# A change to a kernel

A Trainium2 kernel in raw Bass. Each change is traced through the code before it is run; then its result is given, and at the end why.

## The inputs

The reference program's inputs, by name, type and shape:

~~~text
x: float32 [2, 1024, 2048]
ctx_4096: float32 [2, 2048, 2048]
g_xattn: float32 [1]
g_ffn: float32 [1]
L0_xattn_x1_scale: float32 [1]
L0_xattn_x1_zp: float32 [1]
L0_xattn_x2_scale: float32 [1]
L0_xattn_x2_zp: float32 [1]
L0_ffn_U: float32 [2048, 512]
L0_ffn_S: float32 [512]
L0_ffn_V: float32 [2048, 512]
~~~

## The kernel

This version passes the check below. Parts that the changes do not touch are left out, as marked.

~~~python
import concourse.bass as bass
from concourse import mybir
from contextlib import ExitStack
def gated_block_program(nc, x, ctx_in, params, U_t, S, V, out):
    f32, bf16, f16 = mybir.dt.float32, mybir.dt.bfloat16, mybir.dt.float16
    i32, u8 = mybir.dt.int32, mybir.dt.uint8
    ALU, ACT, AX = mybir.AluOpType, mybir.ActivationFunctionType, mybir.AxisListType
    P = 128
    NB, SEQ, D = x.shape
    RANK = V.shape[1]
    KT = D // P
    RT = RANK // P
    W = 512
    HW = 1024
    NQ = D // W
    TB = SEQ // P
    NT = NB * TB
    CK = 2
    CQ = KT // CK
    CB = NQ * CQ
    R = 4
    G = 3
    NST = 10
    CG = 4
    GW = P // CG
    H_PE = (5, 6, 7)
    NU8 = 8
    EPS = 1e-5
    MAGIC = 1.5 * 2.0 ** 23
    XS = 2.0 ** 9
    WS = 2.0 ** 14
    HS = 2.0 ** -15
    x_rows = x.rearrange("b s d -> (b s) d")
    out_rows = out.rearrange("b s d -> (b s) d")
    ctx_k = ctx_in.rearrange("b (k p) n -> b p k n", p=P)
    V_k = V.rearrange("(k p) r -> p k r", p=P)
    U_r = U_t.rearrange("(r p) o -> p r o", p=P)
    es = ExitStack()
    with es:
        def sb(name, shape, dt):
            return es.enter_context(nc.sbuf_tensor(name, shape, dt))
        def sem(name):
            return es.enter_context(nc.semaphore(name))
        q2 = sb("q2", [P, NQ, KT, W], bf16)
        v_hl = sb("v_hl", [P, KT, 2, W], f16)
        u_hl = sb("u_hl", [P, NQ, RT, 2, W], f16)
        ring = sb("ring", [P, R, D], f32)
        corr = sb("corr", [P, D], f32)
        qn = sb("qn", [P, D], bf16)
        qT = sb("qT", [P, 2, KT, P], bf16)
        xn = sb("xn", [P, HW], f32)
        xs = sb("xs", [P, 2, 2, HW], f16)
        xT = sb("xT", [P, 2, 2, KT // 2, P], f16)
        hbuf = sb("hbuf", [P, 2, 2 * RT, P], f16)
        stage = sb("stage", [P, 2, CK, W], f32)
        u8r = sb("u8r", [P, NU8, CK * W], u8)
        ident_b = sb("ident_b", [P, P], bf16)
        ones_f = sb("ones_f", [P, P], f32)
        ones_b = sb("ones_b", [P, P], bf16)
        par = sb("par", [P, 6 + RT], f32)
        const = sb("const", [P, 24], f32)
        st1 = sb("st1", [P, NQ, 6], f32)
# ... lines 63 to 68 left out
        wsc = sb("wsc", [P, 4, 1 + NQ], f32)
        us_scale = sb("us_scale", [P, NQ, RT], f32)
        cy = sb("cy", [P, NQ], f32)
        bank = [es.enter_context(nc.psum_tensor(f"bank{i}", [P, W], f32)) for i in range(8)]
        hs, hT = hbuf[:, 0, :, :], hbuf[:, 1, :, :]
        x_u8 = qn[:, HW:D].bitcast(u8)
        s_all = corr[:, 3 * W:3 * W + RANK]
        v_raw = u_hl[:, :, :, :, :].rearrange("p n r a w -> p (n r) (a w)").bitcast(f32)
        junk = hT.rearrange("p k w -> p (k w)").bitcast(bf16)
        flat2 = lambda a: a.rearrange("p a w -> p (a w)")
        v_room = v_hl[:, :, :, :].rearrange("p k a w -> p k (a w)").bitcast(f32)
        q2_room = q2[:, :, :, :].rearrange("p n k w -> p n (k w)").bitcast(f32)\
            .rearrange("p n (s a w) -> p n s a w", s=4, a=CK)
        stages = [v_room[:, CK * i:CK * i + CK, :] for i in range(8)] + [stage[:, i, :, :] for i in range(2)]
        xT_q = lambda g: xT[:, g, :, :, :].rearrange("p a k w -> p (a k) w").bitcast(bf16)
        q_in = {0: qT[:, 1, :, :], 1: xT_q(0), 2: xT_q(1)}
        qT_of = lambda t: q_in[t] if t < G else qT[:, (t + 1) % 2, :, :]
        hT_of = lambda u: hT if u < NT - 1 else qT[:, 1, 0:2 * RT, :].bitcast(f16)
        u_homes = [(qn[:, :].bitcast(f32), flat2(qT[:, 1, :, :]).bitcast(f32)),
                   (flat2(v_raw[:, 3 * NQ:3 * NQ + 2, :]), flat2(v_raw[:, 3 * NQ + 2:KT, :])),
                   (flat2(stage[:, 0, :, :]), flat2(stage[:, 1, :, :])),
                   (flat2(u8r[:, 0:4, :]).bitcast(f32), flat2(u8r[:, 4:8, :]).bitcast(f32))]
        u_half = lambda n, i: u_homes[n][i]
        u_raw = lambda n, r: u_homes[n][r // 2][:, r % 2 * W:(r % 2 + 1) * W]
        (C_R1, C_R2, C_C1, C_C2, C_NC1, C_NC2, _, C_F2, C_TG1, C_TG2, C_AF1, C_AF2, C_A, C_AFF,
         C_SMAX, C_SMIN, C_TV, C_EPS, C_WARM) = [const[:, i:i + 1] for i in range(19)]
        C_R, C_C, C_NC, C_F, C_TG, C_AF = [const[:, i:i + 2] for i in range(0, 12, 2)]
        P_S1, P_S2, P_Z1, P_Z2 = [par[:, i:i + 1] for i in range(4)]
        P_S, P_Z, P_G, s_col = par[:, 0:2], par[:, 2:4], par[:, 4:6], par[:, 6:6 + RT]
        par_in = sem("par_in")
        x_in = [[sem(f"x_in{i}_{n}") for n in range(NQ)] for i in range(R)]
        s_in = sem("s_in")
        stage_in = [sem(f"stage_in{i}") for i in range(NST)]
# ... lines 102 to 106 left out
        hT_in = sem("hT_in")
        hT_written = sem("hT_written")
        hT_copied = sem("hT_copied")
        ident_free = sem("ident_free")
# ... lines 111 to 126 left out
        colsum_summed = sem("colsum_summed")
        corr_ready = sem("corr_ready")
# ... lines 129 to 151 left out
        y_done = sem("y_done")
# ... lines 153 to 162 left out
        MIXED = [(6, 0), (6, 1), (7, 0), (6, 2), (6, 3), (7, 1), (7, 2), (7, 3)]
        unit = lambda t, n: G * n + t if t < G else 6 * NQ + MIXED.index((t, n)) if t in (6, 7) else NQ * t + n
        part_count = lambda t, h=1: 2 * t + h + 1 if t < G else 2 * G + t - G + 1
        WHOLE = (27, 31)
        POOL_WHOLE = (1, 2, 3, 4, 5)
# ... lines 168 to 173 left out
        h_bank = lambda u: bank[3 + u % 2]
        h_dma = lambda u: u + 1 - sum(v <= u for v in H_PE)
        ident_h = ident_b[:, :].bitcast(f16)
# ... lines 177 to 179 left out
        KORD = [[12, 13, 14, 15, 8, 9, 10, 11], [0, 1, 2, 3, 4, 5, 6, 7]]
        VORD = [k // 2 for g in KORD for k in g[::2]]
        VP = KT // 2
        GROUPS = ((0, 1), (1, NQ + 1))
# ... lines 184 to 195 left out
        LANDED = {c: 16 * sum(SPOT[i][1] is SPOT[c][1] for i in range(c + 1)) for c in range(2 * CB)}
        NEXT = {SPOT[c][2]: c for c in range(CB, 2 * CB) if SPOT[c][2] is not None}
        block = es.enter_context(nc.Block())
        @block.gpsimd
        def _(pool):
            def op2(c):
                b, n, i = chunk(c)
                if c in POOL_WHOLE:
                    pool.wait_ge(SPOT[c][1], LANDED[c])
                    nc.gpsimd.tensor_scalar(u8r[:, c % NU8, :], flat2(SPOT[c][0]), C_R2, P_Z2, ALU.mult, ALU.add)\
                        .then_inc(ctx_u8_pool, 1)
                    pool.wait_ge(ctx_u8_pool, POOL_WHOLE.index(c) + 1)
                else:
                    pool.wait_ge(ctx_u8, act_u8(c))
                if c == 0:
                    pool.wait_ge(centre_ready, 1)
                if b > 0:
                    pool.wait_ge(s1_done, unit(TB * b - 1, n) + 1)
                nc.gpsimd.tensor_scalar(q2_chunk(c), u8r[:, c % NU8, :], C_NC2, 1.0, ALU.add, ALU.mult)\
                    .then_inc(q2_pool, 1)
            def pre_row(t):
                pool.wait_ge(q_u8, part_count(t))
                pool.wait_ge(row_ready, t + 1)
                nc.gpsimd.tensor_scalar(xt(t), xt(t), bvec[:, t % R, 1:2], 1.0, ALU.add, ALU.mult).then_inc(x1_row, 1)
            def pre(t, n):
                pool.wait_ge(x1_row, t + 1)
                pool.wait_ge(corr_ready, NQ * (t // TB) + n + 1)
                nc.gpsimd.tensor_tensor(xq(t, n), xq(t, n), corr[:, n * W:(n + 1) * W], ALU.add).then_inc(x1_pre, 1)
            nc.gpsimd.memset(ident_b[:, :], 0.0).then_inc(setup_ready, 1)
# ... lines 225 to 242 left out
            for t in range(G, NT):
# ... lines 244 to 246 left out
                if t == G:
                    pool.wait_ge(t_written, 2 * G)
                    nc.gpsimd.memset(ident_h, 0.0).then_inc(ident_free, 1)
                    pool.wait_ge(ident_free, 1)
                    nc.gpsimd.affine_select(out=ident_h, in_=ident_h, compare_op=ALU.not_equal, fill=1.0, base=0,
# ... lines 252 to 262 left out
        def _(sp):
            def load_x(t, n):
                if t >= R:
                    sp.wait_ge(y_stored[t % R][n], 16 * (t // R))
                sp.dma_start(xq(t, n), x_rows[t * P:(t + 1) * P, n * W:(n + 1) * W]).then_inc(x_in[t % R][n], 16)
            def load_chunk(c):
                b, n, i = chunk(c)
                if c >= NST and c - NST in WHOLE:
                    sp.wait_ge(ctx_u8_dve, WHOLE.index(c - NST) + 1)
                elif c >= NST and c - NST in POOL_WHOLE:
                    sp.wait_ge(ctx_u8_pool, POOL_WHOLE.index(c - NST) + 1)
                elif c >= NST:
                    sp.wait_ge(ctx_u8, act_u8(c - NST))
                sp.dma_start(SPOT[c][0], ctx_k[b, :, CK * i:CK * i + CK, n * W:(n + 1) * W]).then_inc(SPOT[c][1], 16)
            def load_v(j):
                sp.dma_start(v_raw[:, 2 * j:2 * j + 2, :], V_k[:, 2 * j:2 * j + 2, :]).then_inc(v_in[j], 16)
            def q_transpose(t):
                sp.wait_ge(qn_ready, part_count(t))
                if t > G:
                    sp.wait_ge(s1_done, S1_END(t - 2 if t > G + 1 else 0))
                sp.dma_start_transpose(qT_of(t), qn[:, :]).then_inc(qT_in, 16)
            def x_transpose_half(u, g):
                sp.wait_ge(xs_hi, 2 * u + g + 1)
                sp.wait_ge(xs_lo, 2 * u + g + 1)
                if u >= 1:
                    sp.wait_ge(mm3_half, 2 * (u - 1) + g + 1)
                else:
                    sp.wait_ge(s1_done, S1_END(G - 1))
                sp.dma_start_transpose(xT[:, g, :, :, :].rearrange("p a k w -> p (a k) w"),
                                       flat2(xs[:, g, :, :])).then_inc(xT_in[g], 16)
            def x_transpose(u):
                x_transpose_half(u, 0)
                x_transpose_half(u, 1)
            def h_transpose(u):
                sp.wait_ge(h_hi, u + 1)
                sp.wait_ge(h_lo, u + 1)
                if u == 0:
                    sp.wait_ge(sq_done, 16)
                if u == NT - 1:
                    sp.wait_ge(s1_done, S1_END(NT - 2))
                elif u >= 1:
                    sp.wait_ge(y_done, NQ * u)
                sp.dma_start_transpose(hT_of(u), hs.rearrange("p k w -> p (k w)")).then_inc(hT_in, 16)
            def store(u, n):
                sp.wait_ge(y_ready, NQ * u + n + 1)
                sp.dma_start(out_rows[u * P:(u + 1) * P, n * W:(n + 1) * W], xq(u, n)).then_inc(y_stored[u % R][n], 16)
            def turn(u, h=True, x=None, x_last=None):
                store(u, 0)
                store(u, 1)
                if x is not None:
                    x_transpose(x)
                if u + R < NT:
                    load_x(u + R, 0)
                store(u, 2)
                if h:
                    h_transpose(u + 1)
                if u + R < NT:
                    load_x(u + R, 1)
                store(u, 3)
                if x_last is not None:
                    x_transpose(x_last)
                if u + R < NT:
                    load_x(u + R, 2)
                    load_x(u + R, 3)
# ... lines 327 to 372 left out
            x_transpose(2)
            store(0, 0)
            h_transpose(1)
            store(0, 1)
            load_x(4, 0)
            load_x(4, 1)
            store(0, 2)
            store(0, 3)
            load_x(4, 2)
            load_x(4, 3)
            x_transpose(3)
            q_transpose(4)
            turn(1)
            q_transpose(5)
            turn(2)
            x_transpose(4)
            for n in range(NQ):
                store(3, n)
            q_transpose(6)
            for n in range(NQ):
                load_x(7, n)
            x_transpose_half(5, 0)
            x_transpose_half(5, 1)
            h_transpose(4)
            q_transpose(7)
            x_transpose(6)
            for n in range(NQ):
                store(4, n)
            load_x(8, 0)
            x_transpose_half(7, 0)
            load_x(8, 1)
            x_transpose_half(7, 1)
            load_x(8, 2)
            load_x(8, 3)
            turn(5, False)
            q_transpose(8)
            turn(6, False)
            q_transpose(9)
            turn(7, False)
            q_transpose(10)
            x_transpose(8)
            x_transpose(9)
            h_transpose(8)
            for u in range(TB, NT - 2):
                if u + 3 < NT:
                    q_transpose(u + 3)
                x_transpose(u + 2)
                turn(u)
            h_transpose(NT - 1)
            turn(NT - 2, False)
            turn(NT - 1, False)
            for i in range(R):
                for n in range(NQ):
                    sp.wait_ge(y_stored[i][n], 16 * (NT // R))
        @block.tensor
        def _(pe):
            def q_pieces(t, h):
                if t == 2:
                    pe.wait_ge(t_read, h + 1)
                pe.wait_ge(qn_ready, part_count(t, h))
                dst = bank[4 + 2 * (t % 2) + h][:, :].bitcast(bf16)
                for k in range(8):
                    mm = nc.tensor.transpose(dst[:, k * P:(k + 1) * P], qn[:, (8 * h + k) * P:(8 * h + k + 1) * P],
                                             ident_b[:, :])
                mm.then_inc(t_written, 1)
            def need_chunk(c):
                if on_dve(c):
                    pe.wait_ge(q2_dve, dve_count(c))
                else:
                    pe.wait_ge(q2_pool, pool_count(c))
            def colsum(b, n, k0=0, k1=KT):
                if k0 == 0 and b == 0 and n >= 2:
                    pe.wait_ge(corr_ready, n - 1)
                if k0 == 0 and b > 0:
                    if n < NQ - 1:
                        pe.wait_ge(x1_ready, S1_END(TB - 1))
                    else:
                        pe.wait_ge(h_hi, TB - 1)
                        pe.wait_ge(h_lo, TB - 1)
                for k in range(k0, k1):
                    if k % CK == 0:
                        need_chunk(CB * b + CQ * n + k // CK)
                    if b == 0:
                        mm = nc.tensor.matmul(colsum_bank(b, n)[:, :], ones_b[:, :], q2[:, n, k, :],
                                              start=(k == 0), stop=(k == KT - 1))
                    else:
                        g = k % CG * GW
                        mm = nc.tensor.matmul(colsum_bank(b, n)[g:g + GW, :], ones_b[:, g:g + GW], q2[:, n, k, :],
                                              start=(k < CG), stop=(k >= KT - CG), tile_position=(0, g))
                if k1 == KT:
                    mm.then_inc(colsum_done, 1)
            def colsum_total(n):
                pe.wait_ge(parts_ready, n + 1)
                nc.tensor.matmul(colsum_bank(1, n)[:, :], ones_f[:, :], corr[:, n * W:(n + 1) * W],
                                 start=True, stop=True).then_inc(colsum_summed, 1)
            def s1_part(t, n, k0=0, k1=KT):
                i = unit(t, n)
                if k0 == 0:
                    if t < G:
                        if n == 0:
                            pe.wait_ge(t_read, 2 * t + 1)
                        if n >= 2:
                            pe.wait_ge(x1_ready, unit(t, n - 2) + 1)
                    else:
                        if n == 0:
                            pe.wait_ge(qT_in, 16 * (t - G + 1))
                        if i < NQ * G + 3:
                            pe.wait_ge(x1_ready, unit(i - NQ * G, 2) + 1)
                        else:
                            pe.wait_ge(x1_ready, i - 2)
                        if t == TB and n == 0:
                            pe.wait_ge(corr_ready, 2 * NQ - 1)
                for k in range(k0, k1):
                    if t < G and n == 0 and k == KT // 2:
                        pe.wait_ge(t_read, 2 * t + 2)
                    mm = nc.tensor.matmul(unit_bank(t, n)[:, :], qT_of(t)[:, k, :], q2[:, n, k, :],
                                          start=(k == 0), stop=(k == KT - 1))
                if k1 == KT:
                    mm.then_inc(s1_done, 1)
            def s1(t):
                for n in range(NQ):
                    s1_part(t, n)
            def mm3(u):
                if u == 0:
                    pe.wait_ge(corr_ready, NQ - 1)
                elif u == 1:
                    pe.wait_ge(x1_ready, unit(0, NQ - 1) + 1)
                    pe.wait_ge(norm_ready, 1)
                else:
                    pe.wait_ge(h_hi, u - 1)
                    pe.wait_ge(h_lo, u - 1)
                if u - 2 in H_PE:
                    pe.wait_ge(hT_copied, H_PE.index(u - 2) + 1)
                if u == TB:
                    pe.wait_ge(corr_ready, 2 * NQ)
                for g in range(2):
                    pe.wait_ge(xT_in[g], 16 * (u + 1))
                    for a, k in enumerate(KORD[g]):
                        if u == 0 and a % 2 == 0:
                            pe.wait_ge(split_hi, VORD.index(k // 2) + 1)
                        for half in range(2):
                            nc.tensor.matmul(h_bank(u)[:, :], xT[:, g, half, k % 8, :], v_hl[:, k, 0, :],
                                             start=(g == 0 and a == 0 and half == 0), stop=False)
                    for a, k in enumerate(KORD[g]):
                        if u == 0 and a % 2 == 0:
                            pe.wait_ge(split_lo, VORD.index(k // 2) + 1)
                        mm = nc.tensor.matmul(h_bank(u)[:, :], xT[:, g, 0, k % 8, :], v_hl[:, k, 1, :],
                                              start=False, stop=(g == 1 and a == 7))
                    mm.then_inc(mm3_half, 1)
            def h_pieces(u):
                if u == H_PE[0]:
                    pe.wait_ge(ident_ready, 2)
                pe.wait_ge(h_hi, u + 1)
                pe.wait_ge(h_lo, u + 1)
                dst = h_bank(u)[:, :].bitcast(f16)
                for k in range(2 * RT):
                    mm = nc.tensor.transpose(dst[:, k * P:(k + 1) * P], hs[:, k, :], ident_h)
                mm.then_inc(hT_written, 1)
            def mm4(u):
                if u in H_PE:
                    pe.wait_ge(hT_copied, H_PE.index(u) + 1)
                else:
                    pe.wait_ge(hT_in, 16 * h_dma(u))
                for n in range(NQ):
                    i = NQ * u + n
                    if i < 2:
                        pe.wait_ge(x1_ready, unit(1 + i, NQ - 1) + 1)
                    elif i == 2:
                        pe.wait_ge(corr_ready, NQ)
                        pe.wait_ge(norm_ready, 2)
                    else:
                        pe.wait_ge(y_ready, i - 2)
                    if u == 0:
                        pe.wait_ge(split_hi, VP + RT * (n + 1))
                    if u == TB - 1 and n == 2:
                        for j in range(NQ - 1):
                            colsum_total(j)
                    t_hi, t_lo = hT_of(u)[:, 0:RT, :], hT_of(u)[:, RT:2 * RT, :]
                    for r in range(RT):
                        nc.tensor.matmul(y_bank(i)[:, :], t_hi[:, r, :], u_hl[:, n, r, 0, :], start=(r == 0), stop=False)
                        nc.tensor.matmul(y_bank(i)[:, :], t_lo[:, r, :], u_hl[:, n, r, 0, :], start=False, stop=False)
                    for r in range(RT):
                        if u == 0:
                            pe.wait_ge(split_lo, VP + RT * n + r + 1)
                        mm = nc.tensor.matmul(y_bank(i)[:, :], t_hi[:, r, :], u_hl[:, n, r, 1, :],
                                              start=False, stop=(r == RT - 1))
                    mm.then_inc(y_done, 1)
            def norm_sums(g):
                c0, c1 = 8 * g, 8 * g + 8
                pe.wait_ge(sq_done, c1)
                if g == 0:
                    pe.wait_ge(corr_ready, NQ - 1)
                    dst = bank[3][:, c0:c1]
                else:
                    pe.wait_ge(corr_ready, NQ)
                    dst = bank[7][:, c0:c1]
                nc.tensor.matmul(dst, ones_f[:, :], ssq[:, c0:c1], start=True, stop=True).then_inc(norm_sum, 1)
            pe.wait_ge(setup_ready, 4)
            pe.wait_ge(ident_ready, 1)
            colsum(0, 0, 0, CK)
            q_pieces(0, 0)
            q_pieces(0, 1)
# ... lines 575 to 590 left out
            for t in range(G):
                s1_part(t, 0, 7 * CK, KT)
            for n in range(1, NQ):
                for i in range(CQ):
                    colsum(0, n, CK * i, CK * i + CK)
                    for t in range(G if n < NQ - 1 else 1):
                        s1_part(t, n, CK * i, CK * i + CK)
            s1_part(1, NQ - 1)
            s1_part(2, NQ - 1, 0, 12)
            norm_sums(0)
            s1_part(2, NQ - 1, 12)
            s1(G)
            mm3(0)
            norm_sums(1)
            mm3(1)
            mm4(0)
            mm3(2)
            mm4(1)
            mm3(3)
            s1(4)
            mm4(2)
            s1(5)
            mm4(3)
            mm3(4)
            for i, (t, n) in enumerate(MIXED):
                if i == 2:
                    mm3(5)
                s1_part(t, n)
            mm4(4)
            h_pieces(5)
            mm3(6)
            mm4(5)
            h_pieces(6)
            mm3(7)
            mm4(6)
            h_pieces(7)
            for n in range(NQ - 1):
                colsum(1, n)
            mm4(7)
            colsum(1, NQ - 1)
            s1_part(8, 0)
            colsum_total(NQ - 1)
            for n in range(1, NQ):
                s1_part(8, n)
            s1(9)
            mm3(8)
            s1(10)
            for u in range(TB, NT - 1):
                mm3(u + 1)
                mm4(u)
                if u + 3 < NT:
                    s1(u + 3)
            mm4(NT - 1)
        @block.scalar
        def _(act):
            def op1(c):
                act.wait_ge(SPOT[c][1], LANDED[c])
                if c >= NU8 and c < CB or c >= CB + NU8:
                    if on_dve(c - NU8):
                        act.wait_ge(q2_dve, dve_count(c - NU8))
                    else:
                        act.wait_ge(q2_pool, pool_count(c - NU8))
                nc.scalar.activation(u8r[:, c % NU8, :], flat2(SPOT[c][0]), ACT.Identity,
                                     bias=P_Z2, scale=C_R2).then_inc(ctx_u8, 1)
            def refill(c):
                b, n, i = chunk(c)
                if SPOT[c][2] is not None:
                    act.wait_ge(ctx_u8, act_u8(SPOT[c][2]))
                act.dma_start(SPOT[c][0], ctx_k[b, :, CK * i:CK * i + CK, n * W:(n + 1) * W]).then_inc(SPOT[c][1], 16)
            def stream(a, b):
                for i in range(a, b):
                    op1(CB + i)
                    if CB + i in NEXT:
                        refill(NEXT[CB + i])
            def op2(t):
                if t < G:
                    for h in range(2):
                        act.wait_ge(q_u8, part_count(t, h))
                        if h == 1:
                            act.wait_ge(qn_ready, part_count(t, 0))
                        nc.scalar.activation(qn[:, h * HW:(h + 1) * HW], x_u8[:, h * HW:(h + 1) * HW], ACT.Identity,
                                             bias=C_NC1, accum_out=r1p[:, t % R, h:h + 1]).then_inc(qn_ready, 1)
                else:
                    act.wait_ge(q_u8, part_count(t))
                    if t >= R:
                        act.wait_ge(row_ready, t - R + 1)
                    nc.scalar.activation(qn[:, :], x_u8, ACT.Identity, bias=C_NC1,
                                         accum_out=r1p[:, t % R, 0:1]).then_inc(qn_ready, 1)
            def qT_half(t, h):
                act.wait_ge(t_written, 2 * t + h + 1)
                nc.scalar.activation(qT_of(t)[:, 8 * h:8 * h + 8, :].rearrange("p k w -> p (k w)"),
                                     bank[4 + 2 * (t % 2) + h][:, :].bitcast(bf16), ACT.Copy).then_inc(t_read, 1)
            def root1(t):
                act.wait_ge(var1_ready, t + 1)
                nc.scalar.activation(ln1[:, t % 2, 3:4], ln1[:, t % 2, 1:2], ACT.Sqrt, bias=C_EPS).then_inc(root1_ready, 1)
            def root2(u):
                act.wait_ge(var2_ready, u + 1)
                nc.scalar.activation(ln2[:, u % 2, 3:4], ln2[:, u % 2, 1:2], ACT.Sqrt, bias=C_EPS).then_inc(root2_ready, 1)
            def weight_root(g):
                w0, w1 = GROUPS[g]
                act.wait_ge(norm_total, g + 1)
                nc.scalar.activation(wsc[:, 1, w0:w1], wsc[:, 0, w0:w1], ACT.Sqrt).then_inc(norm_root, 1)
            def x_hi_half(u, g):
                scale, bias = ln2[:, u % 2, 8:9], ln2[:, u % 2, 9:10]
                act.wait_ge(ln2_ready, u + 1)
                if u > 0:
                    act.wait_ge(xT_in[g], 16 * u)
                nc.scalar.activation(xs[:, g, 0, :], xhalf(u, g), ACT.Identity, bias=bias, scale=scale).then_inc(xs_hi, 1)
            def x_hi(u):
                x_hi_half(u, 0)
                x_hi_half(u, 1)
            def hid_hi(u):
                act.wait_ge(mm3_half, 2 * u + 2)
                if u - 1 in H_PE:
                    act.wait_ge(hT_written, H_PE.index(u - 1) + 1)
                elif u > 0:
                    act.wait_ge(hT_in, 16 * h_dma(u - 1))
                else:
                    act.wait_ge(s1_done, S1_END(G - 1))
                nc.scalar.activation(hs[:, 0:RT, :].rearrange("p k w -> p (k w)"), h_bank(u)[:, :], ACT.Copy, scale=HS)\
                    .then_inc(h_hi, 1)
            def hT_copy(u):
                act.wait_ge(hT_written, H_PE.index(u) + 1)
                act.wait_ge(y_done, NQ * u)
                nc.scalar.activation(hT[:, :, :].rearrange("p k w -> p (k w)"), h_bank(u)[:, :].bitcast(f16), ACT.Copy)\
                    .then_inc(hT_copied, 1)
            def column_parts(n):
                act.wait_ge(colsum_done, NQ + n + 1)
                act.wait_ge(x1_pre, unit(TB - 1, n) + 1)
                nc.scalar.activation(corr[:, n * W:(n + 1) * W], colsum_bank(1, n)[:, :], ACT.Copy,
                                     scale=1.0 / GW).then_inc(parts_ready, 1)
            def column_correction(b, n):
                if b > 0:
                    act.wait_ge(colsum_summed, n + 1)
                else:
                    act.wait_ge(colsum_done, n + 1)
                    if n == 0:
                        act.wait_ge(const_ready, 1)
                    elif n == NQ - 1:
                        act.wait_ge(smax_ready, 1)
                nc.scalar.activation(corr[:, n * W:(n + 1) * W], colsum_bank(b, n)[:, :], ACT.Identity,
                                     bias=C_AFF, scale=C_AF1).then_inc(corr_ready, 1)
            squares = [0]
            def square(i, src):
                if squares[0]:
                    act.wait_ge(sq_done, squares[0])
                squares[0] += 1
                nc.scalar.activation(junk, src, ACT.Square, accum_out=ssq[:, i:i + 1]).then_inc(sq_done, 1)
            def v_square(j):
                act.wait_ge(v_in[j], 16)
                square(j, v_raw[:, 2 * j:2 * j + 2, :].rearrange("p k w -> p (k w)"))
            def u_squares(n):
                act.wait_ge(u_in[n], 32)
                for i in range(2):
                    square(8 + 2 * n + i, u_half(n, i))
            def v_high(i):
                act.wait_ge(norm_ready, 1)
                k = slice(2 * VORD[i], 2 * VORD[i] + 2)
                if i == 0:
                    act.wait_ge(ctx_u8, act_u8(CB - 1))
                    act.wait_ge(ctx_u8_dve, len(WHOLE))
                    act.wait_ge(ctx_u8_pool, len(POOL_WHOLE))
                nc.scalar.activation(v_hl[:, k, 0, :], v_raw[:, k, :], ACT.Copy, scale=wsc[:, 3, 0:1])\
                    .then_inc(split_hi, 1)
            def u_high(n):
                act.wait_ge(norm_ready, 2)
                act.wait_ge(split_lo, VP + RT * (0, 0, 0, 2)[n])
                for r in range(RT):
                    nc.scalar.activation(u_hl[:, n, r, 0, :], u_raw(n, r), ACT.Copy, scale=us_scale[:, n, r:r + 1])\
                        .then_inc(split_hi, 1)
# ... lines 761 to 829 left out
            root2(3)
            x_hi(3)
            hid_hi(2)
            root1(4)
            op2(4)
            act.wait_ge(split_lo, VP + RT * NQ)
            refill(CB)
            refill(CB + 1)
            stream(0, 2)
            root1(5)
            op2(5)
            root2(4)
            x_hi(4)
            stream(2, 4)
            hid_hi(3)
            root2(5)
            root1(6)
            x_hi_half(5, 0)
            op2(6)
            x_hi_half(5, 1)
            stream(4, 6)
            hid_hi(4)
            root1(7)
            op2(7)
            stream(6, 8)
            hid_hi(5)
            stream(8, 11)
            root2(6)
            x_hi(6)
            stream(11, 13)
            act.wait_ge(s1_done, S1_END(TB - 1))
            for i in range(16, 20):
                refill(CB + i)
            root2(7)
            x_hi(7)
            stream(13, 16)
            hT_copy(5)
            stream(16, 20)
            hid_hi(6)
            stream(20, 26)
            hT_copy(6)
            stream(26, 28)
            root1(8)
            stream(28, 30)
            op2(8)
            hid_hi(7)
            stream(30, 32)
            hT_copy(7)
            root1(9)
            for n in range(NQ - 1):
                column_parts(n)
            for n in range(NQ - 1):
                column_correction(1, n)
            op2(9)
            column_parts(3)
            column_correction(1, 3)
            root1(10)
            op2(10)
            root2(8)
            x_hi(8)
            root2(9)
            x_hi(9)
            hid_hi(8)
            for u in range(TB, NT - 1):
                if u + 2 < NT:
                    root2(u + 2)
                    x_hi(u + 2)
                if u + 3 < NT:
                    root1(u + 3)
                    op2(u + 3)
                hid_hi(u + 1)
        @block.vector
        def _(dve):
            ts, stt, tt = nc.vector.tensor_scalar, nc.vector.scalar_tensor_tensor, nc.vector.tensor_tensor
            smalls = [0]
            def step(ins):
                smalls[0] += 1
                ins.then_inc(small, 1)
                dve.wait_ge(small, smalls[0])
            def early(ins):
                smalls[0] += 1
                ins.then_inc(small, 1)
            def ratios():
                dve.wait_ge(par_in, 16)
                nc.vector.reciprocal(C_R, P_S).then_inc(ratio_ready, 1)
                dve.wait_ge(ratio_ready, 1)
                step(ts(C_C, P_Z, 0.0, 255.0, ALU.max, ALU.min))
                step(ts(C_C, C_C, MAGIC, None, ALU.add))
                step(ts(C_C, C_C, MAGIC, None, ALU.subtract))
                ts(C_NC, C_C, -1.0, None, ALU.mult).then_inc(centre_ready, 1)
                dve.wait_ge(centre_ready, 1)
            def constants():
                step(tt(C_F, P_Z, C_C, ALU.subtract))
                dve.wait_ge(tanh_ready, 1)
                step(ts(C_A, C_TG1, P_S1, P_S2, ALU.mult, ALU.mult))
                step(ts(C_AF, C_F, C_A, -1.0, ALU.mult, ALU.mult))
                ts(C_AFF, C_AF1, -float(D), C_F2, ALU.mult, ALU.mult).then_inc(const_ready, 1)
                dve.wait_ge(const_ready, 1)
            def largest_s():
                dve.wait_ge(s_in, 16)
                step(nc.vector.tensor_reduce(C_SMAX, s_all, AX.X, ALU.max))
                step(nc.vector.tensor_reduce(C_SMIN, s_all, AX.X, ALU.min))
                ts(C_SMAX, C_SMIN, -1.0, C_SMAX, ALU.mult, ALU.max).then_inc(smax_ready, 1)
                dve.wait_ge(smax_ready, 1)
            def sums1(t):
                for n in range(NQ):
                    dve.wait_ge(x_in[t % R][n], 16 * (t // R + 1))
                    ins = nc.vector.bn_stats(st1[:, n, :], xq(t, n))
                ins.then_inc(st_done, 1)
            def variance1(t):
                mean, var, neg, _, half_var = [ln1[:, t % 2, i:i + 1] for i in range(5)]
                dve.wait_ge(st_done, t + 1)
                nc.vector.bn_aggr(ln1[:, t % 2, 0:2], st1[:, :, :]).then_inc(var1_ready, 1)
                dve.wait_ge(var1_ready, t + 1)
                early(ts(neg, mean, -1.0, None, ALU.mult))
                early(ts(half_var, var, EPS, -0.5, ALU.add, ALU.mult))
            def quantise(t):
                neg, root, half_var, y, ratio, a, scale, bias = [ln1[:, t % 2, i:i + 1] for i in range(2, 10)]
                dve.wait_ge(root1_ready, t + 1)
                step(nc.vector.reciprocal(y, root))
                early(ts(ratio, y, C_R1, None, ALU.mult))
                step(ts(a, half_var, y, y, ALU.mult, ALU.mult))
                step(ts(scale, a, 1.5, ratio, ALU.add, ALU.mult))
                step(ts(bias, neg, scale, P_Z1, ALU.mult, ALU.add))
                if 0 < t <= G:
                    dve.wait_ge(t_written, 2 * t)
                elif t > G:
                    dve.wait_ge(qT_in, 16 * (t - G))
                if t == R:
                    dve.wait_ge(split_lo, VP + RT)
                if t < G:
                    for h in range(2):
                        ts(x_u8[:, h * HW:(h + 1) * HW], ring[:, t % R, h * HW:(h + 1) * HW], scale, bias,
                           ALU.mult, ALU.add).then_inc(q_u8, 1)
                else:
                    ts(x_u8, xt(t), scale, bias, ALU.mult, ALU.add).then_inc(q_u8, 1)
            def row_correction(t):
                dve.wait_ge(qn_ready, part_count(t))
                if t >= R:
                    dve.wait_ge(x1_row, t - R + 1)
                if t < G:
                    ins = ts(bvec[:, t % R, 1:2], r1p[:, t % R, 0:1], r1p[:, t % R, 1:2], C_AF2, ALU.add, ALU.mult)
                else:
                    ins = ts(bvec[:, t % R, 1:2], r1p[:, t % R, 0:1], C_AF2, None, ALU.mult)
                ins.then_inc(row_ready, 1)
            def op2(c):
                if c in WHOLE:
                    dve.wait_ge(SPOT[c][1], LANDED[c])
                    if c >= NU8:
                        dve.wait_ge(q2_dve, dve_count(c - NU8))
                    ts(u8r[:, c % NU8, :], flat2(SPOT[c][0]), C_R2, P_Z2, ALU.mult, ALU.add).then_inc(ctx_u8_dve, 1)
                    dve.wait_ge(ctx_u8_dve, WHOLE.index(c) + 1)
                else:
                    dve.wait_ge(ctx_u8, act_u8(c))
                ts(q2_chunk(c), u8r[:, c % NU8, :], C_NC2, None, ALU.add).then_inc(q2_dve, 1)
            def x1_unit(t, n):
                i = unit(t, n)
                dve.wait_ge(x1_pre, i + 1)
                dve.wait_ge(s1_done, i + 1)
                stt(xq(t, n), unit_bank(t, n)[:, :], C_A, xq(t, n), ALU.mult, ALU.add).then_inc(x1_ready, 1)
                dve.wait_ge(x1_ready, i + 1)
                nc.vector.bn_stats(st2[:, t % R, n, :], xq(t, n)).then_inc(st2_ready, 1)
            def x1_units(t, ns):
                for n in ns:
                    x1_unit(t, n)
            def variance2(u):
                mean, var, neg, _, half_var = [ln2[:, u % 2, i:i + 1] for i in range(5)]
                dve.wait_ge(st2_ready, S1_END(u))
                if u >= 2:
                    dve.wait_ge(xs_hi, 2 * (u - 1))
                nc.vector.bn_aggr(ln2[:, u % 2, 0:2], st2[:, u % R, :, :]).then_inc(var2_ready, 1)
                dve.wait_ge(var2_ready, u + 1)
                early(ts(neg, mean, -1.0, None, ALU.mult))
                early(ts(half_var, var, EPS, -0.5, ALU.add, ALU.mult))
            def scale2(u):
                neg, root, half_var, y, scaled, a, scale, bias = [ln2[:, u % 2, i:i + 1] for i in range(2, 10)]
                dve.wait_ge(root2_ready, u + 1)
                step(nc.vector.reciprocal(y, root))
                early(ts(scaled, y, XS, None, ALU.mult))
                step(ts(a, half_var, y, y, ALU.mult, ALU.mult))
                step(ts(scale, a, 1.5, scaled, ALU.add, ALU.mult))
                ts(bias, neg, scale, None, ALU.mult).then_inc(ln2_ready, 1)
            def stats2(u):
                variance2(u)
                scale2(u)
            def x_lo_half(u, g):
                mean, scale = ln2[:, u % 2, 0:1], ln2[:, u % 2, 8:9]
                if 2 * u + g > 0:
                    dve.wait_ge(xs_lo, 2 * u + g)
                ts(xn[:, :], xhalf(u, g), mean, scale, ALU.subtract, ALU.mult).then_inc(xn_ready, 1)
                dve.wait_ge(xn_ready, 2 * u + g + 1)
                dve.wait_ge(xs_hi, 2 * u + g + 1)
                tt(xs[:, g, 1, :], xn[:, :], xs[:, g, 0, :], ALU.subtract).then_inc(xs_lo, 1)
            def x_lo(u):
                x_lo_half(u, 0)
                x_lo_half(u, 1)
            def hid_lo(u):
                dve.wait_ge(h_hi, u + 1)
                flat = lambda a: a.rearrange("p k w -> p (k w)")
                stt(flat(hs[:, RT:2 * RT, :]), h_bank(u)[:, :], HS, flat(hs[:, 0:RT, :]), ALU.mult, ALU.subtract)\
                    .then_inc(h_lo, 1)
            def y_unit(u, n):
                i = NQ * u + n
                dve.wait_ge(y_done, i + 1)
                stt(xq(u, n), y_bank(i)[:, :], cy[:, n:n + 1], xq(u, n), ALU.mult, ALU.add).then_inc(y_ready, 1)
            def y_units(u):
                for n in range(NQ):
                    y_unit(u, n)
            def norm_sum_up(g):
                w0, w1 = GROUPS[g]
                dve.wait_ge(norm_sum, g + 1)
                if g == 0:
                    sums = bank[3][:, 0:8]
                else:
                    sums = bank[7][:, 8:16].rearrange("p (n a) -> p n a", a=2)
                nc.vector.tensor_reduce(wsc[:, 0, w0:w1], sums, AX.X, ALU.add).then_inc(norm_total, 1)
            def norm(g):
                w0, w1 = GROUPS[g]
                root, power, scale = [wsc[:, i, w0:w1] for i in range(1, 4)]
                dve.wait_ge(norm_root, g + 1)
                step(ts(root, root, C_SMAX if g else 1.0, 1e-30, ALU.mult, ALU.max))
                step(ts(power.bitcast(i32), root.bitcast(i32), 0x7F800000, None, ALU.bitwise_and))
                step(nc.vector.reciprocal(scale, power))
                step(ts(scale, scale, WS, None, ALU.mult))
                if g == 0:
                    step(ts(C_TV, power, 1.0 / (XS * HS * WS * WS), None, ALU.mult))
                    ts(C_TV, C_TV, C_TG2, None, ALU.mult).then_inc(norm_ready, 1)
                else:
# ... lines 1058 to 1062 left out
            def v_low(i):
                k = slice(2 * VORD[i], 2 * VORD[i] + 2)
                dve.wait_ge(split_hi, i + 1)
                stt(v_hl[:, k, 1, :], v_raw[:, k, :], wsc[:, 3, 0:1], v_hl[:, k, 0, :], ALU.mult, ALU.subtract)\
                    .then_inc(split_lo, 1)
            def u_low(n):
                for r in range(RT):
                    dve.wait_ge(split_hi, VP + RT * n + r + 1)
                    stt(u_hl[:, n, r, 1, :], u_raw(n, r), us_scale[:, n, r:r + 1], u_hl[:, n, r, 0, :],
                        ALU.mult, ALU.subtract).then_inc(split_lo, 1)
            ratios()
            sums1(0)
# ... lines 1075 to 1168 left out
            y_unit(3, 0)
            quantise(6)
            y_unit(3, 1)
            y_unit(3, 2)
            y_unit(3, 3)
            row_correction(6)
            x_lo(5)
            hid_lo(4)
            sums1(7)
            variance1(7)
            quantise(7)
            x1_units(6, (0, 1))
            row_correction(7)
            hid_lo(5)
            x1_unit(7, 0)
            x1_units(6, (2, 3))
            stats2(6)
            x_lo_half(6, 0)
            x1_unit(7, 1)
            x_lo_half(6, 1)
            x1_units(7, (2, 3))
            stats2(7)
            y_unit(4, 0)
            x_lo_half(7, 0)
            y_unit(4, 1)
            x_lo_half(7, 1)
            y_unit(4, 2)
            y_unit(4, 3)
            y_unit(5, 0)
            hid_lo(6)
            y_unit(5, 1)
            sums1(8)
            variance1(8)
            y_unit(5, 2)
            y_unit(5, 3)
            quantise(8)
            hid_lo(7)
            row_correction(8)
            y_unit(6, 0)
            y_unit(6, 1)
            sums1(9)
            variance1(9)
            y_unit(6, 2)
            y_unit(6, 3)
            quantise(9)
            y_unit(7, 0)
            y_unit(7, 1)
            row_correction(9)
            sums1(10)
            y_unit(7, 2)
            y_unit(7, 3)
            variance1(10)
            quantise(10)
            x1_unit(8, 0)
            row_correction(10)
            x1_units(8, (1, 2, 3))
            stats2(8)
            x_lo(8)
            x1_units(9, range(NQ))
            stats2(9)
            x_lo(9)
            hid_lo(8)
            x1_units(10, (0, 1))
            sums1(11)
            x1_unit(10, 2)
            for u in range(TB, NT):
                if u + 2 < NT:
                    x1_unit(u + 2, 3)
                    stats2(u + 2)
                    if u + 3 < NT:
                        variance1(u + 3)
                        quantise(u + 3)
                    x_lo(u + 2)
                    if u + 3 < NT:
                        row_correction(u + 3)
                if u + 1 < NT:
                    hid_lo(u + 1)
                y_units(u)
                if u + 3 < NT:
                    x1_units(u + 3, (0, 1))
                    if u + 4 < NT:
                        sums1(u + 4)
                    x1_unit(u + 3, 2)
_SCALARS = ['L0_xattn_x1_scale', 'L0_xattn_x2_scale', 'L0_xattn_x1_zp', 'L0_xattn_x2_zp', 'g_xattn', 'g_ffn']
_OUTS = [((2, 1024, 2048), 'float32')]
def kernel(**inputs):
# ... lines 1255 to 1260 left out
    S = _np.asarray(inputs['L0_ffn_S'])
# ... lines 1262 to 1264 left out
    for name, a in (('x', inputs['x']), ('ctx_4096', inputs['ctx_4096']), ('params', params),
# ... lines 1266 to 1268 left out
        args.append(nc.dram_tensor(f"in_{name}_dram", a.shape, _mybir.dt.from_np(a.dtype), kind="ExternalInput").ap())
    for i, (shape, dtype) in enumerate(_OUTS):
        dt = _mybir.dt.from_np(_np.dtype(dtype))
        args.append(nc.dram_tensor(f"out_{i}_dram", shape, dt, kind="ExternalOutput").ap())
# ... lines 1273 to 1276 left out
~~~

## The check

Each version is built for the chip and then run in the instruction-level simulator with its race detector on. The run must end, and the outputs must be finite and agree with the reference within bounds. A version can fail by a data race, a semaphore race, a deadlock, NaN or inf, wrong values, a read of memory that it has not written, or a refusal by the build. The simulator fills memory that was never written with NaN and refuses most reads of bytes that still belong to an earlier tile.

## Change 1, to the kernel above

~~~diff
--- before.py
+++ after.py
@@ -30,6 +30,7 @@
     XS = 2.0 ** 9
     WS = 2.0 ** 14
     HS = 2.0 ** -15
+    TOTALS = {6: (0, 1), 7: (2, 3)}
     x_rows = x.rearrange("b s d -> (b s) d")
     out_rows = out.rearrange("b s d -> (b s) d")
     ctx_k = ctx_in.rearrange("b (k p) n -> b p k n", p=P)
@@ -83,7 +84,7 @@
         xT_q = lambda g: xT[:, g, :, :, :].rearrange("p a k w -> p (a k) w").bitcast(bf16)
         q_in = {0: qT[:, 1, :, :], 1: xT_q(0), 2: xT_q(1)}
         qT_of = lambda t: q_in[t] if t < G else qT[:, (t + 1) % 2, :, :]
-        hT_of = lambda u: hT if u < NT - 1 else qT[:, 1, 0:2 * RT, :].bitcast(f16)
+        hT_of = lambda u: hs if u == H_PE[0] else hT if u < NT - 1 else qT[:, 1, 0:2 * RT, :].bitcast(f16)
         u_homes = [(qn[:, :].bitcast(f32), flat2(qT[:, 1, :, :]).bitcast(f32)),
                    (flat2(v_raw[:, 3 * NQ:3 * NQ + 2, :]), flat2(v_raw[:, 3 * NQ + 2:KT, :])),
                    (flat2(stage[:, 0, :, :]), flat2(stage[:, 1, :, :])),
@@ -396,16 +397,11 @@
             h_transpose(4)
             q_transpose(7)
             x_transpose(6)
-            for n in range(NQ):
-                store(4, n)
-            load_x(8, 0)
+            turn(4, False)
+            turn(5, False)
             x_transpose_half(7, 0)
-            load_x(8, 1)
+            q_transpose(8)
             x_transpose_half(7, 1)
-            load_x(8, 2)
-            load_x(8, 3)
-            turn(5, False)
-            q_transpose(8)
             turn(6, False)
             q_transpose(9)
             turn(7, False)
@@ -480,8 +476,8 @@
                             pe.wait_ge(x1_ready, unit(i - NQ * G, 2) + 1)
                         else:
                             pe.wait_ge(x1_ready, i - 2)
-                        if t == TB and n == 0:
-                            pe.wait_ge(corr_ready, 2 * NQ - 1)
+                        if t == TB and n < 3:
+                            pe.wait_ge(corr_ready, NQ + n + 1)
                 for k in range(k0, k1):
                     if t < G and n == 0 and k == KT // 2:
                         pe.wait_ge(t_read, 2 * t + 2)
@@ -544,8 +540,8 @@
                         pe.wait_ge(y_ready, i - 2)
                     if u == 0:
                         pe.wait_ge(split_hi, VP + RT * (n + 1))
-                    if u == TB - 1 and n == 2:
-                        for j in range(NQ - 1):
+                    if u in TOTALS and n == 2:
+                        for j in TOTALS[u]:
                             colsum_total(j)
                     t_hi, t_lo = hT_of(u)[:, 0:RT, :], hT_of(u)[:, RT:2 * RT, :]
                     for r in range(RT):
@@ -615,23 +611,22 @@
             for i, (t, n) in enumerate(MIXED):
                 if i == 2:
                     mm3(5)
+                elif i == 3:
+                    h_pieces(5)
                 s1_part(t, n)
             mm4(4)
-            h_pieces(5)
+            mm4(5)
             mm3(6)
-            mm4(5)
+            colsum(1, 0)
             h_pieces(6)
+            colsum(1, 1)
+            mm4(6)
             mm3(7)
-            mm4(6)
+            colsum(1, 2)
             h_pieces(7)
-            for n in range(NQ - 1):
-                colsum(1, n)
+            colsum(1, 3)
             mm4(7)
-            colsum(1, NQ - 1)
-            s1_part(8, 0)
-            colsum_total(NQ - 1)
-            for n in range(1, NQ):
-                s1_part(8, n)
+            s1(8)
             s1(9)
             mm3(8)
             s1(10)
@@ -707,12 +702,15 @@
                     act.wait_ge(hT_in, 16 * h_dma(u - 1))
                 else:
                     act.wait_ge(s1_done, S1_END(G - 1))
+                if u == H_PE[1]:
+                    act.wait_ge(y_done, NQ * u)
                 nc.scalar.activation(hs[:, 0:RT, :].rearrange("p k w -> p (k w)"), h_bank(u)[:, :], ACT.Copy, scale=HS)\
                     .then_inc(h_hi, 1)
             def hT_copy(u):
                 act.wait_ge(hT_written, H_PE.index(u) + 1)
-                act.wait_ge(y_done, NQ * u)
-                nc.scalar.activation(hT[:, :, :].rearrange("p k w -> p (k w)"), h_bank(u)[:, :].bitcast(f16), ACT.Copy)\
+                if u != H_PE[0]:
+                    act.wait_ge(y_done, NQ * u)
+                nc.scalar.activation(hT_of(u).rearrange("p k w -> p (k w)"), h_bank(u)[:, :].bitcast(f16), ACT.Copy)\
                     .then_inc(hT_copied, 1)
             def column_parts(n):
                 act.wait_ge(colsum_done, NQ + n + 1)
@@ -853,6 +851,7 @@
             op2(7)
             stream(6, 8)
             hid_hi(5)
+            hT_copy(5)
             stream(8, 11)
             root2(6)
             x_hi(6)
@@ -861,27 +860,28 @@
             for i in range(16, 20):
                 refill(CB + i)
             root2(7)
-            x_hi(7)
+            x_hi_half(7, 0)
             stream(13, 16)
-            hT_copy(5)
-            stream(16, 20)
+            x_hi_half(7, 1)
+            stream(16, 22)
+            root1(8)
+            stream(22, 24)
+            op2(8)
+            stream(24, 26)
             hid_hi(6)
-            stream(20, 26)
             hT_copy(6)
-            stream(26, 28)
-            root1(8)
-            stream(28, 30)
-            op2(8)
+            column_parts(0)
+            column_parts(1)
+            root1(9)
+            stream(26, 32)
+            column_correction(1, 0)
+            column_correction(1, 1)
+            op2(9)
             hid_hi(7)
-            stream(30, 32)
             hT_copy(7)
-            root1(9)
-            for n in range(NQ - 1):
-                column_parts(n)
-            for n in range(NQ - 1):
-                column_correction(1, n)
-            op2(9)
+            column_parts(2)
             column_parts(3)
+            column_correction(1, 2)
             column_correction(1, 3)
             root1(10)
             op2(10)
@@ -1191,34 +1191,34 @@
             y_unit(4, 0)
             x_lo_half(7, 0)
             y_unit(4, 1)
-            x_lo_half(7, 1)
             y_unit(4, 2)
             y_unit(4, 3)
             y_unit(5, 0)
-            hid_lo(6)
+            x_lo_half(7, 1)
             y_unit(5, 1)
+            y_unit(5, 2)
+            y_unit(5, 3)
             sums1(8)
             variance1(8)
-            y_unit(5, 2)
-            y_unit(5, 3)
             quantise(8)
-            hid_lo(7)
+            hid_lo(6)
             row_correction(8)
+            sums1(9)
+            variance1(9)
             y_unit(6, 0)
             y_unit(6, 1)
-            sums1(9)
-            variance1(9)
+            quantise(9)
             y_unit(6, 2)
             y_unit(6, 3)
-            quantise(9)
+            row_correction(9)
+            hid_lo(7)
+            sums1(10)
             y_unit(7, 0)
+            variance1(10)
             y_unit(7, 1)
-            row_correction(9)
-            sums1(10)
+            quantise(10)
             y_unit(7, 2)
             y_unit(7, 3)
-            variance1(10)
-            quantise(10)
             x1_unit(8, 0)
             row_correction(10)
             x1_units(8, (1, 2, 3))
~~~

### Trace

1. Hunks in order.
 - `TOTALS`: a new dict, used only in `mm4`.
 - `hT_of`: u=5 now lives in `hs`, i.e. `hbuf[:, 0]`.
 - Sync queue: `turn(4, False)` and `turn(5, False)` move ahead of `x_transpose_half(7, ·)`; `q_transpose(8)` moves between its halves.
 - `s1_part`: at t=8 a single wait `corr_ready` 7 becomes waits 5, 6, 7 for n=0, 1, 2.
 - `mm4`: `colsum_total(0), (1)` move to u=6, and `(2), (3)` go to u=7.
 - Tensor order: `h_pieces(5)` enters the MIXED loop, `mm4(5)` precedes `mm3(6)`, and the `colsum(1, n)` calls are spread out.
 - `hid_hi(6)` gains `y_done` 24; `hT_copy(5)` drops its `y_done` wait and writes `hs`.
 - Scalar and vector streams are reordered.

2. Sizes: D=2048 gives NQ=4, KT=16, TB=8, NT=16, CB=32. The RT=4 shape makes `hs` [128, 8, 128] f16, and one bank bitcast to f16 holds 1024 elements. `hT_copy` therefore moves 1024 to 1024. It is a ScalarE read of PSUM and a write to SBUF, which is legal.

3. Can `hT_copy(5)` overwrite `hs` while it is still read? `hid_lo(5)` reads the high half and writes the low half; `h_pieces(5)` waits `h_hi` 6 and `h_lo` 6. Its last transpose raises `hT_written` to 1, and matmuls complete in program order by the Trainium skill's TensorE page. `hT_copy(5)` waits `hT_written` 1. The earlier DMA read of `hs` by `h_transpose(4)` ended before `hid_hi(5)`, which waits `hT_in` 16*h_dma(4) = 80. That closes the write.

4. Who reads `hs` afterwards? `mm4(5)` waits `hT_copied` 1 and reads `hT_of(5)` = `hs`. The next writer, `hid_hi(6)`, has `act.wait_ge(y_done, NQ * u)` = 24, so all of `mm4(0..5)` has finished. `hid_lo(6)` follows `h_hi` 7. `h_transpose(5)` is never issued, so `hT_of(5)` has no DMA writer.

5. `hT` for u=6: `hT_copy(6)` keeps `y_done` 24; the last reader was `mm4(4)`, whose increments end at 20. `hT_copy(7)` waits `y_done` 28, after `mm4(6)`. `h_transpose(8)` waits `y_done` 32. Closed.

6. Banks 3 and 4. `h_bank(5)` is bank 4; `mm3(7)` waits `hT_copied` 1, so the copy out of bank 4 precedes it. `mm3(6)` in bank 3 waits `h_hi` 5 and `h_lo` 5, the readers of `mm3(4)`. `colsum(1, 3)` waits for `h_hi` 7 and `h_lo` 7, which points at bank 3; bank 3 also holds `h_pieces(6)`, read by `hT_copy(6)`. On the tensor queue `colsum(1, 3)` follows `mm4(6)`, which waits `hT_copied` 2. `mm3(8)` waits `corr_ready` 8 and `hT_copied` 2. `mm3(9)` waits `hT_copied` 3. Closed.

7. Does h_pieces(5) inside MIXED deadlock? It needs `hid_hi(5)` (ACT, after `op2(7)` and `stream(6, 8)`) and `hid_lo(5)` (DVE, after `x1_units(6, (0, 1))` and `row_correction(7)`). Units (6,0) and (6,1) are MIXED indices 0 and 1, and (7,0) is index 2, all issued before it. `x1_unit(7, 0)` comes after `hid_lo(5)`. `stats2(6)` needs `root2(6)`, which is after `hT_copy(5)` and `stream(8, 11)`; that stream needs the b=1 chunks 0 to 2, gated for n=0 by `s1_done` 27, already issued. No cycle there.

8. `mm4(5)` before `mm3(6)`: i=20..23 wait `y_ready` 18..21. DVE gives `y_unit(4, ·)` after `x_lo_half(7, 0)`, which needs `x_hi_half(7, 0)`, whose wait is `xT_in[0]` 112 from `x_transpose(6)`, which needs only `mm3(5)`. `x_lo_half(7, 1)` needs `x_hi_half(7, 1)`, after `stream(13, 16)` and before `root1(8)`. ACT's `s1_done` 32 wait needs only MIXED. No cycle.

9. Row 8: `sums1(8)` needs `load_x(8, n)`, issued in `turn(4)` after `store(4, n)`. `root1(8)` follows `variance1(8)`, which sits after `y_unit(5, 3)`. `quantise(8)` is then free, and `op2(8)` precedes `hid_hi(6)`; DVE runs `hid_lo(6)` after `quantise(8)`. `row_correction(8)` now follows `hid_lo(6)`, so it needs `stream(24, 26)`, i.e. chunks up to index 17. Before, `op2(8)` came after `stream(28, 30)`, which needed index 21. The dependence on the Pool queue is weaker here.

10. Row 9 and the totals: `root1(9)` needs `variance1(9)`, after `hid_lo(6)` and `row_correction(8)`; its loads are in `turn(5)`. `mm4(6)` at n=2 waits `parts_ready` 1 and 2; `column_parts(0), (1)` need `colsum(1, 0), (1, 1)`, which are before `mm4(6)` on the tensor queue. `op2(9)` needs `quantise(9)`, after `y_unit(6, 1)`, fed by n=0 and 1 of `mm4(6)`. `hid_hi(7)` then needs `mm3(7)`, after `mm4(6)`; `x_transpose_half(7, ·)` needs `mm3_half` 13 and 14, from `mm3(6)`. Consistent.

11. Tail: `column_parts(2), (3)` follow `hT_copy(7)`; `colsum(1, 2), (1, 3)` precede `mm4(7)`, whose n=2 issues totals 2 and 3. `y_ready` 28 at i=30 needs `y_unit(6, 3)`; 29 at i=31 needs `y_unit(7, 0)`, after `hid_lo(7)` and `sums1(10)` (loads in `turn(6)`). `quantise(10)` waits `root1(10)`, after correction 3, after `colsum_total(3)`. That chain ends. Pool's order of `pre(8, 2)` against chunks 24 to 31 is left out; `corr_ready` 7 now follows `column_parts(3)`, so it cannot be checked fully.

12. `corr` overwrites: `column_parts(n)` waits `x1_pre` unit(7, n)+1 = 27, 30, 31, 32; Pool's last reader of that slice for b=0 is that unit. `column_correction(1, n)` waits `colsum_summed` n+1, after the total read the slice. Totals run in order 0, 1, 2, 3, so the counts match.

13. The split waits in `s1_part(8, n)`. Early waits imply later units use banks 0 to 2, in a three-deep rotation (`x1_ready` i-2). The b=1 column sums 0 to 2 share them. If unit 32 lands in the bank of `colsum_bank(1, 2)`, `corr_ready` 5 would be too little and `s1_part(8, 0)` would race `column_correction(1, 2)`. If `colsum_bank(1, n)` equals `unit_bank(8, n)`, waits 5, 6, 7 are exact. The definitions of `unit_bank` and `colsum_bank` are left out, so neither can be shown. The fourth unit, i=35, waits `x1_ready` 33, so `x1_unit(8, 0)` has read its bank.

14. Vector scratch: `sums1(9)` overwrites `st1` after `variance1(8)` waited `var1_ready`; `sums1(10)` comes after `variance1(9)`; `variance1(10)` reuses `ln1` slot 0 after `quantise(8)`. `quantise(9)` waits `qT_in` 96, which is `q_transpose(8)`. Closed.

15. Forecast: no printed line gives a fault. The riskiest new access is the copy into `hs`, closed by `hT_written` before it and by `y_done` 24 in `hid_hi(6)` after it. The remaining doubt is the bank pairing of step 13, which would be a data race if misaligned. A pass is expected, with that doubt kept.

Verdict before the run: it passes the check (chance of passing: 62 in 100).

### Result

The version failed with a data race.

~~~text
PsumBankConflict: PSUM bank conflict (core 0): PE WRITE(bank2) and the earlier Activation READ(bank2) both use PSUM bank 2, partitions 0-31, and nothing orders them: the earlier instruction is Activation instruction #210 and engine PE is only synchronized with Activation instructions through #209.
Prior Instruction I-4641 : ACT Activation wait:S[colsum_summed]>=3 out=[dt.float32@corr_set+1024:[[2048, 128], [1, 512]]] in=[dt.float32@bank2_set:[[512, 128], [1, 512]], dt.float32@const_set+13:[[24, 128], [1, 1]], dt.float32@const_set+10:[[24, 128], [1, 1]], 0] func=ActivationFunctionType.Identity  update:S[corr_ready]++1
Current Instruction I-2738 :  PE Matmult wait:S[corr_ready]>=5 out=[dt.float32@bank2_set:[[512, 128], [1, 512]]] in=[dt.bfloat16@q2_set:[[32768, 128], [1, 512]], dt.bfloat16@qT_set+2048:[[4096, 128], [1, 128]]] start_tensor_calc=True stop_tensor_calc=False tile_size=(128, 128) tile_position=(0, 0) 
~~~

## Trying a fix

Step 13 names this race as its misaligned case: `s1_part(8, 0)`, the matmul waiting `corr_ready` 5, writes bank 2 while `column_correction(1, 2)`, waiting `colsum_summed` 3, reads it. That read raises `corr_ready` to 7, so unit 32 must wait for 7; later units then inherit it.

~~~diff
--- before.py
+++ after.py
@@ -477,6 +477,6 @@
                         else:
                             pe.wait_ge(x1_ready, i - 2)
-                        if t == TB and n < 3:
-                            pe.wait_ge(corr_ready, NQ + n + 1)
+                        if t == TB and n == 0:
+                            pe.wait_ge(corr_ready, 2 * NQ - 1)
                 for k in range(k0, k1):
                     if t < G and n == 0 and k == KT // 2:
~~~

Count 7 arrives only after corrections 0 to 2 have read their banks, so all of row 8 is covered. The wait adds no cycle: `mm4(7)` already issues totals 2 and 3, and correction 2 needs nothing from `s1(8)`. Correction 3 remains covered by `mm3(8)`, which waits for 8. The remaining risk is a later ordering fault hidden by this stop, especially in the left-out Pool order; a pass is likely. Chance of passing: 88 in 100.

The patched version passed the check.

The run confirms that a wait for 7 before unit (8, 0) removes the reported race and lets the whole check finish, with no further fault that the check finds; the patched version was not run on a chip. The patch cures the fault and adds no order beyond what that unit needs. It gives up the staggered start of row 8, while the change's other reorderings stay.

## Why change 1 failed

`corr_ready` is one running count, raised on the scalar queue in the order of the corrections. A count therefore covers a given correction only when it has reached that correction's place in the order, whatever index the waiting unit has. Before the change, the wait for `2 * NQ - 1` at n=0 covered corrections 0 to 2 of b=1 at once, and queue order carried it to the units behind.

On a chip nothing else printed holds the PE back. The Trainium skill's PSUM page says two engines on one bank and quadrant at once raise `PSUM_COLLISION` and readers get wrong data. An overlap would harm a run, though it depends on timing.

The trace in hindsight. Step 13 stopped short, and the "no printed line gives a fault" of step 15 did not hold. Step 13 stated the fault exactly: "If unit 32 lands in the bank of `colsum_bank(1, 2)`, `corr_ready` 5 would be too little". It then left the bank pairing open, and step 15 set it down as a doubt and forecast a pass.

The printed code points to much of it. Units from i=15 on appear to rotate over three banks, since the general wait is `x1_ready` i-2. Unit (8, 0) is i=32, and 32 mod 3 is 2. The colsum waits for b>0 also point at n=0 to 2 on the rotation's banks and n=3 on an `h_bank`. The mapping n to bank n is the likely reading, and under it unit 32 meets column sum 2; the message confirms bank 2 for that pair. The old wait for 7 at n=0 covered correction 2, a sign that the first unit needed it; the diff removed that with no printed change to the banks.

Step 13 was likely right to put the later units and column sums 0 to 2 on the same three banks. What was missing was the place of unit 32 in that rotation.

Step 8 has two slips that did not decide the result. `y_unit(4, 0)` stands before `x_lo_half(7, 0)` on the vector queue, not after it; only `y_unit(4, 1)` to `y_unit(4, 3)` follow. And `x_transpose(6)` needs more than `mm3(5)`: its halves also wait for `xs_hi` and `xs_lo` 13 and 14.

To carry over. When one wait that covers several buffers is split into per-index waits, compute which physical bank each new index uses under its rotation before matching it to a producer count.
